# A change to a kernel

A Trainium2 kernel in Tile for eight cores. Each change is traced through the code before it is run; then its result is given, and at the end why.

## The inputs

From the reference program:

~~~python
kernel_name = 'mk_seq_postln_d1_jaxref_r4_0025b4'
~~~

The reference program's inputs, by name, type and shape, before any split over the cores:

~~~text
L0_attn_tokens: bfloat16 [8, 1024, 256]
L0_attn_qkv_w: bfloat16 [768, 256]
L0_attn_qkv_b: bfloat16 [768]
L0_attn_out_w: bfloat16 [256, 256]
L0_attn_out_b: bfloat16 [256]
L0_ffn_w_gate: bfloat16 [704, 256]
L0_ffn_w_up: bfloat16 [704, 256]
L0_ffn_w_down: bfloat16 [256, 704]
~~~

## The kernel

This version passes the check below. Lines that stand in the diff are not repeated here, as marked.

~~~python
import numpy as np
from concourse import mybir
from concourse.libnrt import PhysicalAddress, logical_to_physical_core_id
from concourse.replica_groups import get_dma_mask_from_physical
from concourse.masks import make_identity
F32 = mybir.dt.float32
BF = mybir.dt.bfloat16
I32 = mybir.dt.int32
I16 = mybir.dt.int16
ALU = mybir.AluOpType
ACTF = mybir.ActivationFunctionType
AX = mybir.AxisListType
ENG = mybir.EngineType
NT = 8
# ... lines 15 to 24 stand in the diff
    qkvw_d = ins["L0_attn_qkv_w"]
    qkvb_d = ins["L0_attn_qkv_b"]
    ow_d = ins["L0_attn_out_w"]
    ob_d = ins["L0_attn_out_b"]
    wg_d, wu_d, wd_d = ins["L0_ffn_w_gate"], ins["L0_ffn_w_up"], ins["L0_ffn_w_down"]
    out_d = outs[0]
    V, S, G, T = nc.vector, nc.scalar, nc.gpsimd, nc.tensor
    pos = np.arange(1024, dtype=np.float64).reshape(128, NT)
    inv_freq = 1.0 / (2500.0 ** (np.arange(8, dtype=np.float64) / 8))
    th = (pos[:, :, None].astype(np.float32) * inv_freq.astype(np.float32)).astype(np.float64)
    cs = np.zeros((128, 2, NT, 16), np.float32)
    cs[:, 0, :, 0::2] = np.cos(th)
    cs[:, 0, :, 1::2] = np.cos(th)
    cs[:, 1, :, 0::2] = -np.sin(th)
    cs[:, 1, :, 1::2] = np.sin(th)
    cs_d = nc.inline_tensor(np.ascontiguousarray(cs.reshape(128, -1)), name="rope_tab")
    from contextlib import ExitStack
    ctx = ExitStack()
    with ctx:
        cpool = ctx.enter_context(tc.sbuf_pool(name="const", bufs=1))
        wk = ctx.enter_context(tc.sbuf_pool(name="work", bufs=2))
        wk1 = ctx.enter_context(tc.sbuf_pool(name="work1", bufs=1))
        sm = ctx.enter_context(tc.sbuf_pool(name="small", bufs=3))
        ps = ctx.enter_context(tc.psum_pool(name="ps", bufs=1))
        def psum(shape, dtype, tag, bufs):
# ... lines 50 to 73 stand in the diff
        V.memset(onesP[:], 0.0)
        V.memset(onesP[0:1, :], 1.0)
        warm = cpool.tile([128, 1], F32, name="warm")
        V.memset(warm[:], 0.0)
        S.activation(warm[:], warm[:], ACTF.Exp)
        mhalf = cpool.tile([128, 2], F32, name="mhalf")
        G.memset(mhalf[:], -0.5)
# ... lines 81 to 105 stand in the diff
            for kt in range(2):
                for r in range(2):
                    T.transpose(pt[:, kt, r, :], ow[:, r, kt * 128:(kt + 1) * 128], ident[:])
            V.tensor_copy(owT[:].rearrange("p k (r c) -> p k r c", r=2), pt[:])
        def newton_rsqrt(dst, src, n, floor):
            xm = sm.tile([128, n], F32, name="nw_x", tag=f"nw_x{n}")
            V.tensor_scalar(xm[:], src, floor, None, op0=ALU.max)
            y = sm.tile([128, n], F32, name="nw_y", tag=f"nw_y{n}")
            t = sm.tile([128, n], F32, name="nw_t", tag=f"nw_t{n}")
            V.tensor_scalar(t[:].bitcast(I32), xm[:].bitcast(I32), 1, None, op0=ALU.logical_shift_right)
            V.tensor_scalar(y[:].bitcast(I32), t[:].bitcast(I32), -1.0, float(0x5F3759DF), op0=ALU.mult, op1=ALU.add)
            for it in range(2):
                V.tensor_tensor(t[:], y[:], y[:], op=ALU.mult)
                V.scalar_tensor_tensor(t[:], t[:], -0.5, xm[:], op0=ALU.mult, op1=ALU.mult)
                V.scalar_tensor_tensor(dst if it == 1 else y[:], t[:], 1.5, y[:], op0=ALU.add, op1=ALU.mult)
# ... lines 121 to 128 stand in the diff
                o = pq[:, t4, :, :].rearrange("p h f -> p (h f)")
                for kt in range(2):
                    rhs = wT[:, kt, 0:512].rearrange("p (a c) -> p a c", a=2)[:, :, g * 64:g * 64 + 64]
# ... lines 132 to 161 stand in the diff
            for t in range(NT):
                o = pv[:, t, :, :].rearrange("p h f -> p (h f)")
                for kt in range(2):
# ... lines 165 to 242 stand in the diff
                        for h2 in range(2):
# ... lines 244 to 250 stand in the diff
            pv = psum([128, nq, 4, 17], F32, "pv", 1)
            for qt in range(nq):
                for h in range(4):
                    for kt in range(NT):
                        T.matmul(pv[:, qt, h, :], pT[:, h, kt, qt * 128:(qt + 1) * 128], vaug[:, kt, g * 4 + h, :],
                                 start=(kt == 0), stop=(kt == NT - 1))
            rd = sm.tile([128, nq, 4], F32, name="rd", tag=f"rd{nq}")
            V.reciprocal(rd[:], pv[:, :, :, 16])
# ... lines 259 to 265 stand in the diff
                V.bn_stats(st[:], r[:, q, :])
                V.bn_aggr(mv[:, q, :], st[:])
            ve = sm.tile([128, nq], F32, name="ve", tag=f"ve{nq}")
# ... lines 269 to 347 stand in the diff
                for arm in tc.SwitchCoreId([ENG.Pool, ENG.SP], n=N_ARMS):
                    rank = arm.logical % 8
                    base = arm.logical - rank
                    root = logical_to_physical_core_id(base, arm.node_id_4)
                    if rank == 0:
                        tot = 0
                        for rk in range(1, 8):
                            ph = logical_to_physical_core_id(base + rk, arm.node_id_4)
                            tot += bin(get_dma_mask_from_physical(ph, root)).count("1")
                        rv = recv[:, :, t0:t0 + nq, :]
                        cc.wait_inc(cc.sems[bi], tot, acquire=[rv])
                        nc.sync.dma_start(out=outv[1:8, :, t0:t0 + nq, :].rearrange("b p t d -> p b t d"), in_=rv)
                    else:
                        pa = PhysicalAddress.from_phys(root, node_id=arm.node_id_4)
                        cc.remote_dma(recv[:, rank - 1, t0:t0 + nq, :].rearrange("p t d -> p (t d)"),
                                      o[:].rearrange("p t d -> p (t d)"),
                                      remote_sem=cc.sems[bi], pid=pa.pnc, routing_id=pa.rid,
                                      dma_engine_mask=get_dma_mask_from_physical(arm.pa.phys, root))
            bg = []
            def pump(k=1):
                for _ in range(k):
                    while bg:
                        try:
                            next(bg[0])
                            break
# ... lines 373 to 411 stand in the diff
~~~

## The check

Each version is built for the chip and then run in the instruction-level simulator with its race detector on. The run must end, and the outputs must be finite and agree with the reference within bounds. A version can fail by a data race, a semaphore race, a deadlock, NaN or inf, wrong values, a read of memory that it has not written, or a refusal by the build. The simulator fills memory that was never written with NaN and refuses most reads of bytes that still belong to an earlier tile. Tile gives a tile its slot at its first write; tiles of one tag take their slots in the order in which the code first writes them, while other ready work may be reordered; a deadlock over slots is found when the kernel is built. The race detector takes semaphore waits and drains, with what follows from them, as order. Queue order serves between TensorE's matmuls and transposes, except in the row-tile case below; on another engine it does not order a compute instruction's write after an earlier compute instruction's read, whatever the distance. It also counts as data races, when nothing orders them, two engines on one PSUM bank and 32-partition quadrant, reads included; two matmuls from different row tiles of one tiling mode into one bank and quadrant; and two Pool instructions in which different Q7 cores both read or both write the same 16 partitions, the cores being counted from each operand's start partition. A wait on an engine's compute instruction covers its earlier compute instructions. Most reads of SBUF or PSUM bytes last written under another tensor's name are refused, padding included.

## Change 1, to the kernel above

~~~diff
--- before.py
+++ after.py
@@ -15,10 +15,17 @@
 D = 256
 FF = 704
 BLOCKS = [(0, 2), (2, 2), (4, 2), (6, 1), (7, 1)]
-CHUNKS = [(0, 240), (240, 240), (480, 224)]
+UNITS = [(0, 0), (1, 0), (0, 1), (0, 2), (0, 3), (1, 1), (1, 2), (1, 3)] + [(b, g) for b in (2, 3, 4) for g in range(4)]
+LAST = len(BLOCKS) - 1
 N_ARMS = 128
 def input_shard_spec():
-    return {"L0_attn_tokens": (("core_a", "core_b", "hbm"), None, None)}
+    eight = ("core_a", "core_b", "hbm")
+    return {
+        "L0_attn_tokens": (eight, None, None),
+        "L0_ffn_w_gate": (eight, None),
+        "L0_ffn_w_up": (eight, None),
+        "L0_ffn_w_down": (eight, None),
+    }
 def kernel(tc, ins, outs):
     nc = tc.nc
     x_d = ins["L0_attn_tokens"]
@@ -50,24 +57,30 @@
             return ps.tile(shape, dtype, name=tag, tag=tag, bufs=bufs)
         def mm(shape=(128, 512), dtype=F32):
             return psum(list(shape), dtype, "mm", 3)
+        wqkv = cpool.tile([128, 6, D], BF, name="wqkv")
+        wv = qkvw_d[:, :].rearrange("(a r p) d -> p a r d", p=128, a=3)
+        wq4 = wqkv[:].rearrange("p (a r) d -> p a r d", a=3)
+        nc.scalar.dma_start(out=wq4[:, 0:2, 0, :], in_=wv[:, 0:2, 0, :])
         x_nat = cpool.tile([128, NT, D], BF, name="x_nat")
-        nc.sync.dma_start(out=x_nat[:], in_=x_d[0].rearrange("(p t) d -> p t d", t=NT))
-        wqkv = cpool.tile([128, 6, D], BF, name="wqkv")
-        nc.scalar.dma_start(out=wqkv[:], in_=qkvw_d[:, :].rearrange("(r p) d -> p r d", p=128))
+        xv = x_d[0].rearrange("(p t) d -> p t d", t=NT)
+        nc.sync.dma_start(out=x_nat[:, 0:4, :], in_=xv[:, 0:4, :])
+        nc.sync.dma_start(out=x_nat[:, 4:8, :], in_=xv[:, 4:8, :])
         cst = cpool.tile([128, 2, NT, 16], F32, name="cst")
-        nc.sync.dma_start(out=cst[:].rearrange("p a t f -> p (a t f)"), in_=cs_d[:, :])
+        nc.scalar.dma_start(out=cst[:].rearrange("p a t f -> p (a t f)"), in_=cs_d[:, :])
         biasP = cpool.tile([128, 768], BF, name="biasP")
-        G.memset(biasP[:], 0.0)
+        V.memset(biasP[:], 0.0)
         nc.scalar.dma_start(out=biasP[0:1, :], in_=qkvb_d[:].unsqueeze(0))
-        obP = cpool.tile([128, D], BF, name="obP")
-        G.memset(obP[:], 0.0)
-        nc.scalar.dma_start(out=obP[0:1, :], in_=ob_d[:].unsqueeze(0))
-        wall = cpool.tile([128, 3, 1408], BF, name="wall")
-        nc.sync.dma_start(out=wall[:, 0, :], in_=wg_d[:, :].flatten().rearrange("(p f) -> p f", p=128))
-        nc.sync.dma_start(out=wall[:, 1, :], in_=wu_d[:, :].flatten().rearrange("(p f) -> p f", p=128))
-        nc.sync.dma_start(out=wall[:, 2, :], in_=wd_d[:, :].flatten().rearrange("(p f) -> p f", p=128))
+        nc.sync.dma_start(out=wq4[:, 2, 0, :], in_=wv[:, 2, 0, :])
+        nc.sync.dma_start(out=wq4[:, :, 1, :], in_=wv[:, :, 1, :])
+        wsh = cpool.tile([128, 864], BF, name="wsh")
+        G.memset(wsh[64:128, :], 0.0)
+        nc.sync.dma_start(out=wsh[0:88, 0:256], in_=wg_d[:, :])
+        nc.sync.dma_start(out=wsh[0:88, 256:512], in_=wu_d[:, :])
+        nc.sync.dma_start(out=wsh[0:64, 512:864], in_=wd_d[:, :].rearrange("r (b f) -> (r b) f", b=2))
         ow = cpool.tile([128, 2, D], BF, name="ow")
         nc.sync.dma_start(out=ow[:], in_=ow_d[:, :].rearrange("(r p) d -> p r d", p=128))
+        obB = cpool.tile([128, D], BF, name="obB")
+        nc.sync.dma_start(out=obB[:], in_=ob_d[:].partition_broadcast(128))
         ident = cpool.tile([128, 128], BF, name="ident")
         make_identity(nc, ident[:])
         onesP = cpool.tile([128, 128], BF, name="onesP")
@@ -81,25 +94,27 @@
         pads = []
         for g in range(4):
             pad = cpool.tile([128, NT, 2, 4, 32], BF, name=f"pad{g}")
-            G.memset(pad[:], 0.0)
-            G.memset(pad[:, :, 0, :, 16:17], -1.0)
-            G.memset(pad[:, :, 1, :, 16:17], 1.0)
+            eng = V if g == 0 else G
+            eng.memset(pad[:, :, :, :, 16:32], 0.0)
+            eng.memset(pad[:, :, 0, :, 16:17], -1.0)
+            eng.memset(pad[:, :, 1, :, 16:17], 1.0)
             pads.append(pad)
         vaug = cpool.tile([128, NT, 16, 17], BF, name="vaug")
-        G.memset(vaug[:], 1.0)
+        G.memset(vaug[:, :, :, 16:17], 1.0)
         xT = cpool.tile([128, 2, NT, 128], BF, name="xT")
-        for half in range(2):
+        wT = cpool.tile([128, 2, 768], BF, name="wT")
+        def make_wT(cols):
+            pt = mm((128, 2, len(cols), 128), BF)
+            for kt in range(2):
+                for i, r in enumerate(cols):
+                    T.transpose(pt[:, kt, i, :], wqkv[:, r, kt * 128:(kt + 1) * 128], ident[:])
+            S.copy(wT[:].rearrange("p k (r c) -> p k r c", c=128)[:, :, cols[0]:cols[-1] + 1:(cols[1] - cols[0])], pt[:])
+        def make_xT(half):
             pt = mm((128, 2, 4, 128), BF)
             for kt in range(2):
                 for t4 in range(4):
                     T.transpose(pt[:, kt, t4, :], x_nat[:, half * 4 + t4, kt * 128:(kt + 1) * 128], ident[:])
             V.tensor_copy(xT[:, :, half * 4:half * 4 + 4, :], pt[:])
-        wT = cpool.tile([128, 2, 768], BF, name="wT")
-        for kt in range(2):
-            pt = mm((128, 768), BF)
-            for r in range(6):
-                T.transpose(pt[:, r * 128:(r + 1) * 128], wqkv[:, r, kt * 128:(kt + 1) * 128], ident[:])
-            S.copy(wT[:, kt, :], pt[:])
         owT = cpool.tile([128, 2, D], BF, name="owT")
         def make_owT():
             pt = mm((128, 2, 2, 128), BF)
@@ -121,8 +136,13 @@
         qkT = [cpool.tile([128, 2, NT, 128], BF, name=f"qkT{g}") for g in range(4)]
         ssq = cpool.tile([128, 4, NT, 8], F32, name="ssq")
         inv = cpool.tile([128, 4, NT, 8], F32, name="inv")
-        def prep_half(g, half):
+        rots = {}
+        def prep_a(g, half):
             ts_ = slice(half * 4, half * 4 + 4)
+            if half == 0 or g == 0:
+                rots[g] = tuple(wk.tile([128, NT, 8, 16], BF, name=nm, tag=nm) for nm in ("rot", "t2")) + (
+                    wk.tile([128, NT, 8, 16], F32, name="sq", tag="sq", bufs=1),) if half == 0 else rots[g]
+            rot, t2, sq = rots[g]
             pq = mm((128, 4, 8, 16))
             for t4 in range(4):
                 t = half * 4 + t4
@@ -132,30 +152,32 @@
                     T.matmul(o.rearrange("p (a c) -> p a c", a=2), xT[:, kt, t, :], rhs, start=(kt == 0), stop=False)
                 rhs = biasP[:, 0:512].rearrange("p (a c) -> p a c", a=2)[:, :, g * 64:g * 64 + 64]
                 T.matmul(o.rearrange("p (a c) -> p a c", a=2), onesP[:], rhs, start=False, stop=True)
-            rot = wk.tile([128, 4, 8, 16], BF, name="rot", tag="rot")
-            t2 = wk.tile([128, 4, 8, 16], BF, name="t2", tag="t2")
-            sq = wk.tile([128, 4, 8, 16], F32, name="sq", tag="sq")
             ctab = cst[:, 0, ts_, :].unsqueeze(2).to_broadcast([128, 4, 8, 16])
             se = cst[:, 1, ts_, 0::2].unsqueeze(2).to_broadcast([128, 4, 8, 8])
             so = cst[:, 1, ts_, 1::2].unsqueeze(2).to_broadcast([128, 4, 8, 8])
             if g == 0:
-                S.activation(sq[:], pq[:], ACTF.Square)
-            V.tensor_tensor(rot[:], pq[:], ctab, op=ALU.mult)
-            V.tensor_tensor(t2[:, :, :, 0::2], pq[:, :, :, 1::2], se, op=ALU.mult)
-            V.tensor_tensor(t2[:, :, :, 1::2], pq[:, :, :, 0::2], so, op=ALU.mult)
-            V.tensor_tensor(rot[:], rot[:], t2[:], op=ALU.add)
+                S.activation(sq[:, ts_], pq[:], ACTF.Square)
+            V.tensor_tensor(rot[:, ts_], pq[:], ctab, op=ALU.mult)
+            V.tensor_tensor(t2[:, ts_, :, 0::2], pq[:, :, :, 1::2], se, op=ALU.mult)
+            V.tensor_tensor(t2[:, ts_, :, 1::2], pq[:, :, :, 0::2], so, op=ALU.mult)
+        def prep_b(g, t0, n):
+            ts_ = slice(t0, t0 + n)
+            rot, t2, sq = rots[g]
+            E = V if g == 0 else G
+            E.tensor_tensor(rot[:, ts_], rot[:, ts_], t2[:, ts_], op=ALU.add)
             if g != 0:
-                G.tensor_tensor(sq[:], rot[:], rot[:], op=ALU.mult)
-            V.tensor_reduce(ssq[:, g, ts_, :], sq[:], axis=AX.X, op=ALU.add)
+                G.tensor_tensor(sq[:, ts_], rot[:, ts_], rot[:, ts_], op=ALU.mult)
+            V.tensor_reduce(ssq[:, g, ts_, :], sq[:, ts_], axis=AX.X, op=ALU.add)
             newton_rsqrt(inv[:, g, ts_, :].rearrange("p t h -> p (t h)"),
-                         ssq[:, g, ts_, :].rearrange("p t h -> p (t h)"), 32, 1e-24)
-            ib = inv[:, g, ts_, :].unsqueeze(3).to_broadcast([128, 4, 8, 16])
-            pad = pads[g]
-            V.tensor_tensor(pad[:, ts_, :, :, 0:16].rearrange("p t a h f -> p t (a h) f"), rot[:], ib, op=ALU.mult)
+                         ssq[:, g, ts_, :].rearrange("p t h -> p (t h)"), n * 8, 1e-24)
+            ib = inv[:, g, ts_, :].unsqueeze(3).to_broadcast([128, n, 8, 16])
+            E.tensor_tensor(pads[g][:, ts_, :, :, 0:16].rearrange("p t a h f -> p t (a h) f"), rot[:, ts_], ib, op=ALU.mult)
+        def prep_c(g, half):
+            ts_ = slice(half * 4, half * 4 + 4)
             pt = mm((128, 2, 4, 128), BF)
             for a in range(2):
                 for t4 in range(4):
-                    T.transpose(pt[:, a, t4, :], pad[:, half * 4 + t4, a, :, :].rearrange("p h f -> p (h f)"), ident[:])
+                    T.transpose(pt[:, a, t4, :], pads[g][:, half * 4 + t4, a, :, :].rearrange("p h f -> p (h f)"), ident[:])
             V.tensor_copy(qkT[g][:, :, ts_, :], pt[:])
         def prep_v(g):
             pv = mm((128, NT, 4, 16))
@@ -165,78 +187,78 @@
                     T.matmul(o, xT[:, kt, t, :], wT[:, kt, 512 + g * 64:512 + g * 64 + 64], start=(kt == 0), stop=False)
                 T.matmul(o, onesP[:], biasP[:, 512 + g * 64:512 + g * 64 + 64], start=False, stop=True)
             V.tensor_copy(vaug[:, :, g * 4:g * 4 + 4, 0:16], pv[:])
-        def quant(dst, src, nb, tagp, fold=1.0, post=None, pool=None):
+        def quant(dst, src, nb, tag, tree=None, e_xn=None, e_add=None, e_sub=None, e_sc=None, post=None, pool=None):
             pool = pool or wk
             n = nb * 16
-            pb, pn = ([128, 44], [128, 704]) if tagp == "h" else ([128, nb], [128, n])
+            e_xn, e_add, e_sub, e_sc = e_xn or V, e_add or V, e_sub or V, e_sc or V
+            def small(nm):
+                return pool.tile([128, nb], F32, name=nm, tag=tag + nm, padded_shape=[128, 54])
+            def big(nm):
+                return pool.tile([128, n], BF, name=nm, tag=tag + nm, padded_shape=[128, 864])
             s3 = src.rearrange("p (b f) -> p b f", f=16)
-            am = pool.tile([128, nb], F32, name="am", tag=tagp + "am", padded_shape=pb)
-            V.tensor_reduce(am[:], s3, axis=AX.X, op=ALU.max, apply_absolute_value=True)
-            sc = pool.tile([128, nb], F32, name="sc", tag=tagp + "sc", padded_shape=pb)
+            am = small("am")
+            if tree is None:
+                V.tensor_reduce(am[:], s3, axis=AX.X, op=ALU.max, apply_absolute_value=True)
+            else:
+                cur, w = s3, 8
+                tr = pool.tile([128, nb, 8], F32, name="tr", tag=tag + "tr", padded_shape=[128, 44, 8])
+                while w:
+                    o = am[:].unsqueeze(2) if w == 1 else tr[:, :, 0:w]
+                    tree.tensor_tensor(o, cur[:, :, 0:w], cur[:, :, w:2 * w], op=ALU.abs_max)
+                    cur, w = tr[:], w // 2
+            sc = small("sc")
             V.tensor_scalar(sc[:], am[:], 1.0 / 6.0, 1e-12, op0=ALU.mult, op1=ALU.max)
-            iv = pool.tile([128, nb], F32, name="iv", tag=tagp + "iv", padded_shape=pb)
+            iv = small("iv")
             V.reciprocal(iv[:], sc[:])
-            xn = pool.tile([128, n], BF, name="xn", tag=tagp + "xn", padded_shape=pn)
-            V.tensor_tensor(xn[:].rearrange("p (b f) -> p b f", f=16), s3, iv[:].unsqueeze(2).to_broadcast([128, nb, 16]), op=ALU.mult)
-            c = pool.tile([128, n], BF, name="cc", tag=tagp + "cc", padded_shape=pn)
+            xn = big("xn")
+            x3 = xn[:].rearrange("p (b f) -> p b f", f=16)
+            e_xn.tensor_tensor(x3, s3, iv[:].unsqueeze(2).to_broadcast([128, nb, 16]), op=ALU.mult)
+            c = big("cc")
             V.tensor_scalar(c[:].bitcast(I16), xn[:].bitcast(I16), 0x7F80, None, op0=ALU.bitwise_and)
             V.tensor_scalar(c[:].bitcast(I16), c[:].bitcast(I16), float(0x3F80), float(0x0340), op0=ALU.max, op1=ALU.add)
-            V.tensor_tensor(xn[:], xn[:], c[:], op=ALU.add)
-            V.tensor_tensor(xn[:], xn[:], c[:], op=ALU.subtract)
+            e_add.tensor_tensor(xn[:], xn[:], c[:], op=ALU.add)
+            e_sub.tensor_tensor(xn[:], xn[:], c[:], op=ALU.subtract)
             if post is not None:
                 post(sc)
-            V.tensor_tensor(dst.rearrange("p (b f) -> p b f", f=16), xn[:].rearrange("p (b f) -> p b f", f=16),
-                            sc[:].unsqueeze(2).to_broadcast([128, nb, 16]), op=ALU.mult)
-        wgT = cpool.tile([128, 2, FF], BF, name="wgT")
-        wuT = cpool.tile([128, 2, FF], BF, name="wuT")
-        wdT = cpool.tile([128, 6, D], BF, name="wdT")
-        def wprep(m):
+            return e_sc.tensor_tensor(dst.rearrange("p (b f) -> p b f", f=16), x3,
+                                      sc[:].unsqueeze(2).to_broadcast([128, nb, 16]), op=ALU.mult)
+        wmine = cpool.tile([128, 544], BF, name="wmine")
+        every = cpool.tile([128, 8, 544], BF, name="every")
+        def wprep():
             def post(sc):
-                V.tensor_scalar(sc[:], sc[:], 0.5, None, op0=ALU.mult)
-            quant(wall[:, m, :], wall[:, m, :], 88, "w", post=post if m == 1 else None, pool=wk1)
-            if m < 2:
-                dst = (wgT, wuT)[m]
-                for j0, nj in ((0, 8), (8, 3)):
-                    pt = mm((128, nj, 128), BF)
-                    for j in range(nj):
-                        T.transpose(pt[:, j, :], wall[:, m, (j0 + j) * 128:(j0 + j + 1) * 128], ident[:])
-                    for b in range(2):
-                        for par in range(2):
-                            js = [j for j in range(nj) if (j0 + j) % 2 == par]
-                            if not js:
-                                continue
-                            half = (11 * b + j0 + js[0]) % 2
-                            row0 = (11 * b + j0 + js[0]) // 2
-                            k = len(js)
-                            src = pt[:, js[0]:js[-1] + 1:2, b::2]
-                            d3 = dst[:, half, :].rearrange("p (a r) -> p r a", r=11)
-                            lo = row0
-                            i0 = 0
-                            while i0 < k:
-                                r = (lo + i0) % 11
-                                q = (lo + i0) // 11
-                                cnt = min(k - i0, 11 - r)
-                                assert q == 0
-                                V.tensor_copy(d3[:, r:r + cnt, :], src[:, i0:i0 + cnt, :])
-                                i0 += cnt
-            else:
-                for c0, ncnk, rows in ((0, 4, 128), (4, 1, 128), (5, 1, 64)):
-                    pt = mm((128, ncnk, 2, 128), BF)
-                    for ci in range(ncnk):
-                        for b in range(2):
-                            o = b * 704 + (c0 + ci) * 128
-                            T.transpose(pt[0:rows, ci, b, :], wall[:, 2, o:o + rows], ident[:])
-                    d4 = wdT[0:rows, c0:c0 + ncnk, :].rearrange("p c (a b) -> p c b a", b=2)
-                    V.tensor_copy(d4, pt[0:rows])
+                V.tensor_scalar(sc[:, 16:32], sc[:, 16:32], 0.5, None, op0=ALU.mult)
+            quant(wsh[:], wsh[:], 54, "w", post=post, pool=wk1)
+            yield
+            pt = mm((128, 2, 2, 88), BF)
+            for m in range(2):
+                for kt in range(2):
+                    T.transpose(pt[:, m, kt, :], wsh[0:88, m * 256 + kt * 128:m * 256 + (kt + 1) * 128], ident[0:88, 0:88])
+            V.tensor_copy(wmine[:, 0:352], pt[:].rearrange("p a b c -> p (a b c)"))
+            yield
+            pt = mm((128, 3, 64), BF)
+            for c in range(3):
+                rows = 128 if c < 2 else 96
+                T.transpose(pt[0:rows, c, :], wsh[0:64, 512 + c * 128:512 + c * 128 + rows], ident[0:64, 0:64])
+            d4 = wmine[:, 352:544].rearrange("p (c b r) -> p c r b", c=3, b=2)
+            s4 = pt[:].rearrange("p c (r b) -> p c r b", b=2)
+            G.memset(wmine[96:128, 480:544], 0.0)
+            V.tensor_copy(d4[:, 0:2], s4[:, 0:2])
+            V.tensor_copy(d4[0:96, 2], s4[0:96, 2])
+            cc.remote_dma_broadcast_einops(every[:], wmine[:], remote_sem=cc.sems[NB], repeat="R p f -> S p R f")
+            cc.wait_inc(cc.sems[NB], 16, acquire=[every[:]])
+            yield
         attn_tiles = {}
-        def attn_group(bi, g, hook):
+        def attn_unit(ui, bi, g, hook):
             t0, nq = BLOCKS[bi]
             n = nq * 128
             ktn = 512 // n
             qT = qkT[g][:, 0, t0:t0 + nq, :].rearrange("p t c -> p (t c)")
-            pT = wk.tile([128, 4, NT, n], BF, name="pT", tag=f"pT", padded_shape=[128, 4, NT, 256])
-            for kq in range(NT // ktn):
-                for hp in range(2):
+            pT = wk.tile([128, 4, NT, n], BF, name="pT", tag="pT", padded_shape=[128, 4, NT, 256])
+            slots = [(kq, hp) for hp in range(2) for kq in range(NT // ktn)]
+            if ui == 0:
+                slots = [(kq, hp) for kq in range(NT // ktn) for hp in range(2)]
+            for kq, hp in slots:
+                with tc.high_priority():
                     sc = psum([128, 2, ktn, n], F32, "s", 2)
                     for ki in range(ktn):
                         kt = kq * ktn + ki
@@ -244,7 +266,7 @@
                             hs = slice((hp * 2 + h2) * 32, (hp * 2 + h2) * 32 + 32)
                             T.matmul(sc[:, h2, ki, :], qkT[g][hs, 1, kt, :], qT[hs, :], start=True, stop=True)
                     S.activation(pT[:, hp * 2:hp * 2 + 2, kq * ktn:(kq + 1) * ktn, :], sc[:], ACTF.Exp, scale=0.25)
-                    hook()
+                hook()
             return pT
         def pv_part(bi, g, pT):
             t0, nq = BLOCKS[bi]
@@ -259,7 +281,7 @@
             at = attn_tiles[bi]
             V.tensor_tensor(at[:, :, g * 64:g * 64 + 64].rearrange("p t (h f) -> p t h f", f=16), pv[:, :, :, 0:16],
                             rd[:].unsqueeze(3).to_broadcast([128, nq, 4, 16]), op=ALU.mult)
-        def layernorm(dst, r, nq):
+        def layernorm(dst, r, nq, E):
             mv = sm.tile([128, nq, 2], F32, name="mv", tag=f"mv{nq}")
             for q in range(nq):
                 st = sm.tile([128, 6], F32, name="st", tag="st")
@@ -269,79 +291,92 @@
             G.tensor_scalar(ve[:], mv[:, :, 1], 1e-5, None, op0=ALU.add)
             G.tensor_tensor(ve[:], ve[:], mhalf[:, 0:nq], op=ALU.pow)
             for q in range(nq):
-                V.tensor_scalar(dst[:, q, :], r[:, q, :], mv[:, q, 0:1], ve[:, q:q + 1], op0=ALU.subtract, op1=ALU.mult)
+                E.tensor_scalar(dst[:, q, :], r[:, q, :], mv[:, q, 0:1], ve[:, q:q + 1], op0=ALU.subtract, op1=ALU.mult)
         recv = cpool.tile([128, 7, NT, D], BF, name="recv")
         outv = out_d[:, :, :].rearrange("b (p t) d -> b p t d", t=NT)
+        HCH = [(c * 128, 128 if c < 2 else 96, 0, c) for c in range(3)] + [(352 + c * 128, 128 if c < 2 else 96, 1, c) for c in range(3)]
+        def blk(nm, nq, rest, dt):
+            return wk.tile([128, nq] + rest, dt, name=nm, tag=nm, padded_shape=[128, 2] + rest)
         def epilogue(bi):
             t0, nq = BLOCKS[bi]
             at = attn_tiles[bi]
+            tail = bi == LAST
+            E = V if tail else G
+            pool_x = {} if tail else dict(tree=G, e_xn=G, e_add=G, e_sub=G, e_sc=G)
+            pool_h = {} if tail else dict(e_add=G, e_sub=G)
             pt = mm((128, nq, 2, 128), BF)
             for q in range(nq):
                 for kt in range(2):
                     T.transpose(pt[:, q, kt, :], at[:, q, kt * 128:(kt + 1) * 128], ident[:])
-            aT = wk.tile([128, nq, 2, 128], BF, name="aT", tag="aT", padded_shape=[128, 2, 2, 128])
+            aT = blk("aT", nq, [2, 128], BF)
             V.tensor_copy(aT[:], pt[:])
+            xb = blk("xb", nq, [D], F32)
+            G.tensor_tensor(xb[:], x_nat[:, t0:t0 + nq, :], obB[:].unsqueeze(1).to_broadcast([128, nq, D]), op=ALU.add)
             yield
             po = mm((128, nq, D))
             for q in range(nq):
                 for kt in range(2):
-                    T.matmul(po[:, q, :], aT[:, q, kt, :], owT[:, kt, :], start=(kt == 0), stop=False)
-                T.matmul(po[:, q, :], onesP[:], obP[:], start=False, stop=True)
-            r = wk.tile([128, nq, D], F32, name="r", tag="r", padded_shape=[128, 2, D])
-            V.tensor_tensor(r[:], po[:], x_nat[:, t0:t0 + nq, :], op=ALU.add)
-            yield
-            x1 = wk.tile([128, nq, D], F32, name="x1", tag="x1", padded_shape=[128, 2, D])
-            layernorm(x1, r, nq)
-            yield
-            xq = wk.tile([128, nq, D], BF, name="xq", tag="xq", padded_shape=[128, 2, D])
-            quant(xq[:].rearrange("p t d -> p (t d)"), x1[:].rearrange("p t d -> p (t d)"), nq * 16, "h")
+                    T.matmul(po[:, q, :], aT[:, q, kt, :], owT[:, kt, :], start=(kt == 0), stop=(kt == 1))
+            r = blk("r", nq, [D], F32)
+            V.tensor_tensor(r[:], po[:], xb[:], op=ALU.add)
+            yield
+            x1 = blk("x1", nq, [D], F32)
+            layernorm(x1, r, nq, E)
+            yield
+            xq = blk("xq", nq, [D], BF)
+            quant(xq[:].rearrange("p t d -> p (t d)"), x1[:].rearrange("p t d -> p (t d)"), nq * 16, "h", **pool_x)
             yield
             pt = mm((128, nq, 2, 128), BF)
             for q in range(nq):
                 for kt in range(2):
                     T.transpose(pt[:, q, kt, :], xq[:, q, kt * 128:(kt + 1) * 128], ident[:])
-            xqT = wk.tile([128, nq, 2, 128], BF, name="xqT", tag="xqT", padded_shape=[128, 2, 2, 128])
+            xqT = blk("xqT", nq, [2, 128], BF)
             V.tensor_copy(xqT[:], pt[:])
             yield
-            r2 = wk.tile([128, nq, D], F32, name="r2", tag="r2", padded_shape=[128, 2, D])
+            r2 = blk("r2", nq, [D], F32)
+            hs = []
             for q in range(nq):
                 h = wk.tile([128, FF], BF, name="h", tag="h")
-                for (c0, w) in CHUNKS:
-                    pg = mm((128, 2, 240))
-                    for m, wt in ((0, wgT), (1, wuT)):
+                for c in range(2):
+                    pg, pu = mm((128, 4, 88)), mm((128, 4, 88))
+                    for m, pp in ((0, pg), (1, pu)):
                         for kt in range(2):
-                            T.matmul(pg[:, m, 0:w], xqT[:, q, kt, :], wt[:, kt, c0:c0 + w], start=(kt == 0), stop=(kt == 1))
-                    thn = wk.tile([128, 240], F32, name="thn", tag="thn")
-                    S.activation(thn[:, 0:w], pg[:, 0, 0:w], ACTF.Tanh, scale=0.5)
-                    V.scalar_tensor_tensor(thn[:, 0:w], thn[:, 0:w], 1.0, pg[:, 0, 0:w], op0=ALU.add, op1=ALU.mult)
-                    V.tensor_tensor(h[:, c0:c0 + w], thn[:, 0:w], pg[:, 1, 0:w], op=ALU.mult)
+                            o = m * 176 + kt * 88
+                            T.matmul(pp[:], xqT[:, q, kt, :], every[:, c * 4:c * 4 + 4, o:o + 88], start=(kt == 0), stop=(kt == 1))
+                    thn = wk.tile([128, 4, 88], F32, name="thn", tag="thn")
+                    with tc.high_priority():
+                        S.activation(thn[:], pg[:], ACTF.Tanh, scale=0.5)
+                    V.scalar_tensor_tensor(thn[:], thn[:], 1.0, pg[:], op0=ALU.add, op1=ALU.mult)
+                    V.tensor_tensor(h[:, c * 352:(c + 1) * 352].rearrange("p (r f) -> p r f", f=88), thn[:], pu[:], op=ALU.mult)
                     yield
+                hs.append(h)
+            for q in range(nq):
+                h = hs[q]
                 hq = wk.tile([128, FF], BF, name="hq", tag="hq")
-                quant(hq[:], h[:], 44, "h")
+                quant(hq[:], h[:], 44, "h", **pool_h)
                 yield
                 pt = mm((128, 6, 128), BF)
-                for c in range(6):
-                    rows = 128 if c < 5 else 64
-                    T.transpose(pt[0:rows, c, :], hq[:, c * 128:c * 128 + rows], ident[:])
-                hT = wk.tile([128, 6, 128], BF, name="hT", tag="hT")
-                V.tensor_copy(hT[:, 0:5, :], pt[:, 0:5, :])
-                V.tensor_copy(hT[0:64, 5, :], pt[0:64, 5, :])
-                yield
-                pd = mm((128, D))
-                for c in range(6):
-                    rows = 128 if c < 5 else 64
-                    T.matmul(pd[:], hT[0:rows, c, :], wdT[0:rows, c, :], start=(c == 0), stop=(c == 5))
-                V.tensor_tensor(r2[:, q, :], pd[:], x1[:, q, :], op=ALU.add)
+                for i, (o, rows, _, _) in enumerate(HCH):
+                    T.transpose(pt[0:rows, i, :], hq[:, o:o + rows], ident[:])
+                hT = wk.tile([128, 2, 3, 128], BF, name="hT", tag="hT")
+                p4 = pt[:].rearrange("p (b c) q -> p b c q", b=2)
+                V.tensor_copy(hT[:, :, 0:2, :], p4[:, :, 0:2, :])
+                V.tensor_copy(hT[0:96, :, 2, :], p4[0:96, :, 2, :])
+                yield
+                pd = mm((128, 8, 32))
+                for i, (o, rows, b, c) in enumerate(HCH):
+                    w = 352 + c * 64 + b * 32
+                    T.matmul(pd[:], hT[0:rows, b, c, :], every[0:rows, :, w:w + 32], start=(i == 0), stop=(i == 5))
+                V.tensor_tensor(r2[:, q, :], pd[:].rearrange("p r f -> p (r f)"), x1[:, q, :], op=ALU.add)
                 yield
             o = cpool.tile([128, nq, D], BF, name=f"o{bi}")
-            layernorm(o, r2, nq)
+            layernorm(o, r2, nq, E)
             nc.sync.dma_start(out=outv[0, :, t0:t0 + nq, :], in_=o[:])
             out_tiles[bi] = o
             yield
         out_tiles = {}
         NB = len(BLOCKS)
-        with tc.collective(replica_groups=[list(range(8))], shared_outs=[recv[:]], sems=NB) as cc:
-            cc.wait_entry_barrier(synchronizes=[recv[:]])
+        with tc.collective(replica_groups=[list(range(8))], shared_outs=[every[:], recv[:]], sems=NB + 1) as cc:
             def send(bi):
                 t0, nq = BLOCKS[bi]
                 o = out_tiles[bi]
@@ -373,39 +408,53 @@
                         except StopIteration:
                             bg.pop(0)
             def gen_prep(g):
+                prep_a(g, 0)
+                yield
+                prep_a(g, 1)
+                yield
+                prep_b(g, 0, NT)
+                yield
+                prep_c(g, 0)
+                prep_c(g, 1)
+                yield
                 prep_v(g)
                 yield
-                prep_half(g, 0)
-                yield
-                prep_half(g, 1)
-                yield
-            def gen_w():
+            def gen_w2():
+                make_wT([1, 3, 5])
+                yield
+            def gen_ow():
                 make_owT()
                 yield
-                for m in range(3):
-                    wprep(m)
-                    yield
             def gen_epi(bi):
                 yield from epilogue(bi)
                 send(bi)
                 yield
-            prep_half(0, 0)
-            prep_half(0, 1)
-            prep_v(0)
-            bg += [gen_prep(1), gen_prep(2), gen_prep(3), gen_w()]
+            make_wT([0, 2])
+            for half in range(2):
+                make_xT(half)
+                prep_a(0, half)
+                prep_b(0, half * 4, 4)
+                prep_c(0, half)
+            def gen_v0():
+                pt = mm((128, 2, 128), BF)
+                for kt in range(2):
+                    T.transpose(pt[:, kt, :], wqkv[:, 4, kt * 128:(kt + 1) * 128], ident[:])
+                V.tensor_copy(wT[:, :, 512:640], pt[:])
+                prep_v(0)
+                yield
+            bg += [gen_v0(), gen_prep(1), wprep(), gen_w2(), gen_prep(2), gen_ow(), gen_prep(3)]
             pending = None
-            for bi in range(NB):
-                attn_tiles[bi] = wk.tile([128, BLOCKS[bi][1], D], BF, name="attn", tag="attn", padded_shape=[128, 2, D])
-                for g in range(4):
-                    pT = attn_group(bi, g, lambda: pump(1))
-                    if pending is not None:
-                        pv_part(*pending)
-                        if pending[1] == 3:
-                            bg.append(gen_epi(pending[0]))
-                    pending = (bi, g, pT)
+            for ui, (bi, g) in enumerate(UNITS):
+                if bi not in attn_tiles:
+                    attn_tiles[bi] = blk("attn", BLOCKS[bi][1], [D], BF)
+                pT = attn_unit(ui, bi, g, lambda: pump(1))
+                if pending is not None:
+                    pv_part(*pending)
+                    if pending[1] == 3:
+                        bg.append(gen_epi(pending[0]))
+                pending = (bi, g, pT)
             pv_part(*pending)
             while bg:
                 pump()
-            gen = gen_epi(NB - 1)
-            for _ in gen:
+            for _ in gen_epi(LAST):
                 pass
~~~

### Trace

1. Diff in order.
- Constants: UNITS orders the (block, group) pairs. Three FFN weights become sharded.
- Loads: wqkv in three DMAs, x_nat in two. `wall` gives way to `wsh` [128, 864], `obP` to the broadcast `obB`.
- Pads and vaug: narrower memsets. wT is built by column sets.
- prep splits into a/b/c with `rots`; groups 1 to 3 use Pool.
- quant gains engine arguments and an abs_max tree.
- wprep quantises one shard and broadcasts `wmine` into `every`.
- The attention slot order changes, with high priority. The epilogue uses Pool, `every` and 96-row chunks.
- `wait_entry_barrier` goes; sems becomes NB + 1. The background list is reordered.

2. wqkv: does each transpose read a loaded block? `(a r p)` with a=3, r=2 gives block 2a+r. The DMAs fill {0,2}, then 4, then {1,3,5}. make_wT([0,2]) writes slice 0:3:2 and gen_v0 writes columns 512:640 from block 4. Groups 0 and 1 need columns 0:128, 256:384 and 512:640, which those cover. make_wT([1,3,5]) writes 1:6:2, and gen_w2 stands before gen_prep(2). Closed.

3. wsh: is any byte left unwritten? Pool zeroes partitions 64:128 over all 864 columns. The gate and up DMAs fill 0:88 of columns 0:512; the down DMA fills 0:64 of 512:864. Partitions 0:64 come from DMAs and 64:128 from zeros, partly overwritten; Tile orders those writes. A zero block gives sc = 1e-12, iv = 1e12 and product 0, finite. 54 blocks = 16 + 16 + 22; post halves 16:32, which are the up blocks.

4. wmine: two 88-column pieces for each of two matrices fill 0:352. Down shard rows 2r+b transpose into pt[., c, 2r+b]; d4 places them at 352 + c*64 + b*32 + r. For c=2 only 0:96 is copied, and `G.memset(wmine[96:128, 480:544], 0.0)` fills the rest. No unwritten byte goes out, and pt above partition 96 at c=2 is never read.

5. Does the FFN index agree? Gate matmul c reads ranks 4c..4c+3 at m*176 + kt*88, N = 352, F32 1408 B in one bank. h column c*352 + r*88 + f is global row 88*(4c+r) + f. HCH cuts each 352 half into 128, 128, 96; the down operand is column 352 + c*64 + b*32, 32 wide over 8 ranks, so output column 32R + r. Each matches. pt(128, 6, 128) in BF is 1536 B. The copies to hT avoid 96:128 of c=2, and the matmul reads [0:96].

6. pads: transposes read all 32 columns per head. Columns 16:32 are memset and 0:16 are written by prep_b before prep_c. For g=0, prep_b(0, half*4, 4) precedes prep_c(0, half); for the others prep_b covers all NT first. vaug column 16 is memset and 0:16 come from prep_v(g). Closed.

7. Is each tensor emitted before its reader? Blocks with nq=2 pump 8 times a unit, nq=1 four. Unit 0 consumes gen_v0 (1), gen_prep(1) (5) and two wprep steps. Unit 1: wprep 1, gen_w2 1, gen_prep(2) 5, gen_ow 1. Unit 2 is (0,1) and has qkT[1]; its pumps take gen_prep(3). Unit 3 has qkT[2], unit 4 has qkT[3]. pv(0,0) follows unit 1, after prep_v(0). gen_epi(0) is appended after unit 5, when owT and `every` are already emitted.

8. Slot deadlock on `attn` (2 bufs)? Tiles 0 and 1 are both live. Tile 2 is first written by pv(2,0) after unit 9; epi(0) transposes tile 0 in unit 6. Tile 3 is first written after unit 13; epi(1), appended after unit 8, reads tile 1 in unit 9. Tile 4 is first written after unit 17; epi(2), appended after unit 12, reads tile 2 in unit 13. `hs` holds two h tiles in two slots, and generators run one at a time. pg and pu hold two of three mm slots and are freed by Tanh and two Vector ops. `sq` has one slot, taken by g in order after the earlier reduce. No cycle appears.

9. PSUM: s takes 2 x 4096 B, four banks; mm three, pv one; total eight. Different h2 row tiles land in different banks, since ktn*n*4 = 2048. The new 64-, 88- and 96-row operands all start at partition 0, so they bring no second row tile.

10. Pool operands: xb, prep_b, the tree, layernorm and quant touch only SBUF tiles; the Trainium skill's PSUM page bars Pool from PSUM, and every PSUM source stays on Vector or Scalar. The tree halves 16 to 8, 4, 2, 1, and its in-place overlap writes the same elements it reads. Each Pool op keeps partitions 0:128 on both sides, so Q7 cores keep to their own rows.

11. Space: const about 103,400 B, work about 92,200, work1 4,100, small about 4,000; near 204,000 against the SBUF page's roughly 208 KiB (212,992). About 9 KB remains, so it fits.

12. Collective: does the missing entry barrier expose remote writes? `every` and `recv` are const tiles in slots of their own, with no local write; their first local reads come after `cc.wait_inc(..., acquire=...)`. An early remote write therefore meets no local access. sems[NB] is a semaphore apart from the five of send, and NB + 1 are asked for. The wait for 16 fits two increments from each of eight senders, though the broadcast's count is not printed. Whether the collective itself holds a sender until its peer is ready is not printed either; the Trainium skill does not say.

13. Weighing: indices, initialisation, slots and banks close. The riskiest access is the remote write into `every` without the explicit entry barrier; the line that closes it on the reading side is `cc.wait_inc(cc.sems[NB], 16, acquire=[every[:]])`. A pass is forecast, with a residual risk of a race at entry.

Verdict before the run: it passes the check (chance of passing: 69 in 100).

### Result

The version was refused by the build.

~~~text
AssertionError: tensor_tensor on nc.gpsimd: abs_max with in0 dt.float32, in1 dt.float32 and out dt.float32 has no Pool-engine datapath: with a floating-point out the Pool engine runs only pow, or add, subtract and mult on floating-point inputs (neuron-cc: NCC_IBIR766 "the Pool engine only supports pow/add/subtract/mult for float TensorTensor", or NCC_IXCG966 / NCC_IXCG083 when in0 is a 32- or 64-bit integer); use nc.vector.tensor_tensor
~~~

## Trying a fix

The message rejects a tensor_tensor with abs_max on nc.gpsimd, F32 in and out; for a floating-point output Pool has only pow, or add, subtract and mult on floating-point inputs. The only printed abs_max line is `tree.tensor_tensor(o, ..., op=ALU.abs_max)` in quant. The change passes `tree=G` in `pool_x`, so every block before LAST halves the F32 tile `x1` on Pool, 16 to 8, 4, 2, 1. Step 10 looked only at memory spaces and partitions. A repair must take the absolute maximum on Vector. Dropping `tree=G` selects `V.tensor_reduce(..., apply_absolute_value=True)`, the form that wprep and the last block use. The other printed Pool tensor_tensor calls use add, subtract, mult or pow.

~~~diff
--- before.py
+++ after.py
@@ -303,5 +303,5 @@
             tail = bi == LAST
             E = V if tail else G
-            pool_x = {} if tail else dict(tree=G, e_xn=G, e_add=G, e_sub=G, e_sc=G)
+            pool_x = {} if tail else dict(e_xn=G, e_add=G, e_sub=G, e_sc=G)
             pool_h = {} if tail else dict(e_add=G, e_sub=G)
             pt = mm((128, nq, 2, 128), BF)
~~~

No caller passes a tree now, so no abs_max reaches Pool, and the maximum is exact on either path. The tile `tr` is no longer made, which frees 2 x 1408 B per partition. The other four Pool arguments stay. The refusal came while the kernel was being built, so scheduling, the simulator and the race detector have not judged the rest: the collective without its explicit entry barrier, the slots and the Pool layernorm remain the risk. Chance of passing: 75 in 100.

The patched version passed the check.

The run confirms that nothing else in the version is refused or fails the check; the patched version was not run on a chip. The patch cures the fault. It gives up the maximum tree on Pool and leaves quant's `else` branch without a caller, where `tree=G` would be refused again. The text before the patch says that step 10 "looked only at memory spaces and partitions"; it also judged the tree's "in-place overlap".

## Why change 1 failed

The rule that decides the case comes from the message: with a floating-point output, what Pool can run in a `tensor_tensor` depends on the ALU op and the input dtypes, and `abs_max` is outside that set. Before the change `quant` had no engine argument and took its block maximum with `V.tensor_reduce`, so this op never reached Pool.

On a chip. The build refuses this version, so no program exists and nothing reaches a chip.

The trace in hindsight. Step 10 went wrong. It assumed without checking that `op=ALU.abs_max` is an operation Pool has for floats. Its remark that each Pool op keeps partitions 0:128 is also untrue of two new lines, `G.memset(wsh[64:128, :], 0.0)` and `G.memset(wmine[96:128, 480:544], 0.0)`, whose cores are counted from partitions 64 and 96; the patched version keeps both and passes. Listing the op and dtype of each instruction moved to `G` would have set `abs_max` apart: the other new Pool tensor ops use add, subtract or mult.

Step 12 treated `cc.wait_inc` as a wait and left its count open. It only declares a count that this core's later accesses to `every` wait for, and the `repeat=` broadcast is a push in which each sender adds 2 to every receiver, so 16 is right. The entry question left there closes for this check: the patch leaves the collective as it was, and the patched version passed.

To carry over. When a change moves an elementwise instruction to the Pool engine, check its ALU op together with its input and output dtypes, besides where its operands live: by the message, a `tensor_tensor` with a floating-point output there may only be pow, or add, subtract or mult on floating-point inputs.
